# A change to a kernel

A Trainium2 kernel in raw Bass. Each change is traced through the code before it is run; then its result is given, and at the end why.

## The inputs

From the reference program:

~~~python
kernel_name = 'mk_dlrm_tower_d1_rec_r8_d5a166'
~~~

The reference program's inputs, by name, type and shape:

~~~text
dense_ctx: float32 [512, 16]
ids: int32 [512, 40]
tbl_0: float32 [125000, 64]
tbl_1: float32 [1000, 64]
tbl_2: float32 [1000, 64]
tbl_3: float32 [1250, 64]
tbl_4: float32 [1000, 64]
tbl_5: float32 [125000, 64]
tbl_6: float32 [12500, 64]
tbl_7: float32 [12500, 64]
tbl_8: float32 [12500, 64]
tbl_9: float32 [125000, 64]
tbl_10: float32 [12500, 64]
tbl_11: float32 [1000, 64]
tbl_12: float32 [1000, 64]
tbl_13: float32 [12500, 64]
tbl_14: float32 [1250, 64]
tbl_15: float32 [1250, 64]
tbl_16: float32 [1000, 64]
tbl_17: float32 [1000, 64]
tbl_18: float32 [1000, 64]
tbl_19: float32 [1250, 64]
tbl_20: float32 [12500, 64]
tbl_21: float32 [1000, 64]
tbl_22: float32 [1250, 64]
tbl_23: float32 [1250, 64]
tbl_24: float32 [1250, 64]
tbl_25: float32 [1250, 64]
tbl_26: float32 [1250, 64]
tbl_27: float32 [12500, 64]
tbl_28: float32 [1000, 64]
tbl_29: float32 [1250, 64]
tbl_30: float32 [1000, 64]
tbl_31: float32 [1000, 64]
tbl_32: float32 [1000, 64]
tbl_33: float32 [1250, 64]
tbl_34: float32 [1250, 64]
tbl_35: float32 [1250, 64]
tbl_36: float32 [1250, 64]
tbl_37: float32 [1250, 64]
tbl_38: float32 [1250, 64]
tbl_39: float32 [1000, 64]
W_top1: float32 [796, 512]
b_top1: float32 [512]
W_top2: float32 [512, 256]
b_top2: float32 [256]
W_top3: float32 [256, 1]
L0_rec_W: float32 [780, 64, 64]
~~~

## The kernel

This version passes the check below.

~~~python
from contextlib import ExitStack
import numpy as np
import concourse.bass as bass
from concourse import mybir
F32 = mybir.dt.float32
F32R = mybir.dt.float32r
I32 = mybir.dt.int32
ALU = mybir.AluOpType
ACT = mybir.ActivationFunctionType
P = 128
B, F, D = 512, 40, 64
BT = B // P
NPAIR = F // 2
ND = 16
N1, N2 = 512, 256
SEL_ROWS = 32
BANK_TILES = 64
CHUNK_STEPS = 8
SLOTS = 2 * CHUNK_STEPS
RAW, HL, STAT = 3, 2, 3
XB = 3
TR = 125
PICKED = [19, 17, 15]
UNITS = 3
UB, PB = 3, 4
ROW_GROUPS = 8
ROW_SETS = [(12, 14, 16, 18), (8, 9, 10, 11)]
ROW_FIRST_BLOCK = 9
ROW_SPACING = 4
POOL_CHUNKS_EVERY = 1
PLACE_AT_ONCE = 1
ROW_SLACK = 1
POOL_FROM, POOL_TAKES, POOL_EVERY = 66, 1, 2
class Step:
    def __init__(self, k, tiles):
        self.k, self.tiles = k, tiles
        self.group = self.i = self.w = self.pairs = None
        self.on_pool = False
def plan():
    weights, groups, earliest = [], 0, 0
    for k in reversed(range(NPAIR)):
        def pair_step(m):
            return Step(k, [(2 * k + c, (2 * m, 2 * m + 1), ("pair", m)) for c in range(2)])
        ms = [m for m in reversed(range(k + 1, NPAIR)) if k % 2 or m != k + 1]
        sets = [s for s in ROW_SETS if k <= ROW_FIRST_BLOCK and s[0] > k]
        while ms:
            n = len(weights)
            if sets and groups < ROW_GROUPS and n % CHUNK_STEPS <= ROW_SLACK and n >= earliest:
                for i, m in enumerate(sets.pop(0)):
                    ms.remove(m)
                    weights.append(pair_step(m))
                    weights[-1].group, weights[-1].i = groups, i
                for st in weights[n:]:
                    st.pairs = [s.tiles[0][2][1] for s in weights[n:]]
                groups, earliest = groups + 1, n + 4 * ROW_SPACING - 1
            else:
                kept = [m for s in sets for m in s] if groups < ROW_GROUPS else []
                m = next((m for m in ms if m not in kept), ms[0])
                sets = [s for s in sets if m not in s]
                ms.remove(m)
                weights.append(pair_step(m))
        if k % 2:
            weights.append(Step(k, [(2 * k + 1, (2 * k - 1, 2 * k), ("odd", k // 2))]))
        else:
            m = k + 1
            weights.append(Step(k, [(2 * k, (2 * m, 2 * m + 1), ("pair", m)),
                                    (2 * k + 1, (2 * k, 2 * m), ("even", k // 2))]))
    assert groups == ROW_GROUPS
    steps, rows, since = [], [], ROW_SPACING
    for w, st in enumerate(weights):
        st.w = w
        if st.group is not None:
            rows.append(st)
        else:
            steps.append(st)
            since += 1
        if rows and since >= ROW_SPACING:
            steps.append(rows.pop(0))
            since = 1
    steps += rows
    n = 0
    for s, st in enumerate(steps):
        if st.group is None and s >= POOL_FROM and all(kind[0] == "pair" for _, _, kind in st.tiles):
            st.on_pool = n % POOL_EVERY < POOL_TAKES
            n += 1
    return weights, steps
WEIGHTS, STEPS = plan()
NS = len(STEPS)
TILES = [(s, c) for s, st in enumerate(STEPS) if st.group is None for c in range(len(st.tiles))]
NT = len(TILES)
NCHUNK = NS // CHUNK_STEPS
NROWBANK = ROW_GROUPS * 16 // P
NBANK = -(-NT // BANK_TILES)
NZ = NBANK + NROWBANK
LAST = NT - (NBANK - 1) * BANK_TILES
assert NS % CHUNK_STEPS == 0 and ROW_GROUPS * 16 % P == 0 and LAST % 3 == 0
assert NT * 2 + ROW_GROUPS * 16 == F * (F - 1) // 2
def z_index(bank):
    return bank if bank < NBANK - 1 else NZ - 1
def z_place(n):
    bank, i = divmod(n, BANK_TILES)
    q, across = (i % 4, 4) if bank < NBANK - 1 else (i % 3, 3)
    return bank, q, i // across
def z_groups():
    groups, n = [], 0
    while n < NT:
        w = 4 if n // BANK_TILES < NBANK - 1 else 3
        groups.append(list(range(n, n + w)))
        n += w
    return groups
GROUPS = z_groups()
def build(nc, dense_t, ids, ids_t, tables, w_pairs, w1_main, w1_last, w1_dense, b1, w2, b2, w3, out):
    with ExitStack() as ctx:
        def sb(name, shape, dt=F32):
            return ctx.enter_context(nc.sbuf_tensor(name, shape, dt))
        def ps(name, shape):
            return ctx.enter_context(nc.psum_tensor(name, shape, F32))
        def sem(name):
            return ctx.enter_context(nc.semaphore(name))
        idx = sb("idx", [P, BT, F], I32)
        rows = sb("rows", [P, F * BT * D])
        rows_v = rows[:, :].rearrange("p (k q c d) -> p k q c d", k=NPAIR, q=BT, c=2)
        V = sb("V", [P, NPAIR, B])
        VX = sb("VX", [P, 2, B])
        xs = sb("xs", [P, 2, 2, B], F32R)
        X = sb("X", [P, XB, 2, 2, B], F32R)
        wraw = sb("wraw", [P, RAW, SLOTS * D])
        wh = sb("wh", [P, HL, SLOTS * D], F32R)
        wl = sb("wl", [P, HL, SLOTS * D], F32R)
        wst = sb("wst", [P, STAT, SLOTS, 2 * D], F32R)
        prod = sb("prod", [P, PB, 2, B])
        row_prod = sb("row_prod", [P, 2, B])
        zT = sb("zT", [P, NZ, B])
        zb = zT[:, NBANK - 1:NBANK - 1 + NROWBANK].rearrange("p n (q z) -> p n q z", q=BT)
        ident = sb("ident", [P, P])
        sel = sb("sel", [P, 2 * SEL_ROWS - 2])
        b1_sb = sb("b1_sb", [P, N1 // P])
        b2_sb = sb("b2_sb", [P, N2 // P])
        w3_sb = sb("w3_sb", [P, N2 // P])
        y_sb = sb("y_sb", [1, B])
        w1_sb = rows[:, 0:(NZ - 1) * N1].rearrange("p (k n) -> p k n", k=NZ - 1)
        w1_end = sb("w1_end", [P, N1])
        w2_sb = wraw[:, NCHUNK % RAW, :].rearrange("p (k n) -> p k n", k=N1 // P)
        assert (NZ - 1) * N1 <= 6 * 2 * BT * D and N1 // P * N2 == SLOTS * D
        rows_k = rows[:, :].rearrange("p (k n) -> p k n", k=NPAIR)
        pool_prod = [rows_k[:, 17:NPAIR:2, :], rows_k[:, 13:16:2, :], rows_k[:, 6:8, :]]
        POOL_ROWS = 6
        assert not {6, 7, 13} & {m for s in ROW_SETS for m in s} and set(range(15, NPAIR, 2)) == set(PICKED)
        h1 = prod[:, 0:2].rearrange("p a c b -> p (a c) b")
        h2 = prod[:, 2]
        PER = {k: [tables[2 * k + c].shape[0] // TR for c in range(2)] for k in PICKED}
        RMAX = max(max(v) for v in PER.values())
        assert all(tables[2 * k + c].shape[0] == TR * PER[k][c] for k in PICKED for c in range(2))
        tab = rows[:, 0:2 * 2 * RMAX * D].rearrange("p (i c n) -> p i c n", i=2, c=2)
        idb = rows[:, 2 * 2 * RMAX * D:2 * 2 * RMAX * D + 4 * B].bitcast(I32).rearrange("p (i c b) -> p i c b", i=2, c=2)
        picked_under = -(-(4 * RMAX * D + 4 * B) // (2 * BT * D))
        one = zT[:, 0:2 * UNITS, :].rearrange("p (u c) b -> p u c b", c=2)
        row0 = sb("row0", [P, 2 * len(PICKED)])
        U = [ps(f"U{i}", [P, 2, B]) for i in range(UB)]
        zp = ps("zp", [P, B])
        T = ps("T", [P, B])
        ids_in = sem("ids_in")
        small_in = sem("small_in")
        w_mlp_in = sem("w_mlp_in")
        ident0, ident_ready = sem("ident0"), sem("ident_ready")
        sel0, sel_ready = sem("sel0"), sem("sel_ready")
        w1_zeroed = sem("w1_zeroed")
        rows_in = [sem(f"rows_in{k}") for k in range(NPAIR)]
        transposed = sem("transposed")
        v_saved, t_saved = sem("v_saved"), sem("t_saved")
        vx_in = sem("vx_in")
        x_low = sem("x_low")
        x_in = [sem(f"x_in{i}") for i in range(XB)]
        row0_ready = sem("row0_ready")
        table_in = [sem(f"table_in{i}") for i in range(2)]
        one_made, one_used = sem("one_made"), sem("one_used")
        raw_in = [sem(f"raw_in{i}") for i in range(RAW)]
        w_high, w_low, pool_w_low = sem("w_high"), sem("w_low"), sem("pool_w_low")
        w_placed = sem("w_placed")
        u_done = sem("u_done")
        mult_done = sem("mult_done")
        u_copied, pool_done = sem("u_copied"), sem("pool_done")
        row_mult, row_summed = sem("row_mult"), sem("row_summed")
        r_transposed, r_saved = sem("r_transposed"), sem("r_saved")
        z_done = sem("z_done")
        z_saved = sem("z_saved")
        h_done, h_saved = sem("h_done"), sem("h_saved")
        y_done, y_saved, y_out = sem("y_done"), sem("y_saved"), sem("y_out")
        last_step_of = {st.k: s for s, st in enumerate(STEPS)}
        first_step_of = {st.k: s for s, st in reversed(list(enumerate(STEPS)))}
        sum_steps = [s for s, st in enumerate(STEPS) if st.group is None]
        row_steps = [s for s, st in enumerate(STEPS) if st.group is not None]
        pool_steps = [s for s, st in enumerate(STEPS) if st.on_pool]
        dve_steps = [s for s in sum_steps if not STEPS[s].on_pool]
        row_number = {s: i for i, s in enumerate(row_steps)}
        pool_number = {s: i for i, s in enumerate(pool_steps)}
        dve_number = {s: i for i, s in enumerate(dve_steps)}
        last_step_of_chunk = {}
        for s, st in enumerate(STEPS):
            j = st.w // CHUNK_STEPS
            last_step_of_chunk[j] = max(s, last_step_of_chunk.get(j, 0))
        place_after = {max(CHUNK_STEPS * (j - 2) + 2, last_step_of_chunk.get(j - STAT, -1) + 1): j
                       for j in range(2, NCHUNK)}
        R_AT = 8
        order = [("T", NPAIR - 1), ("T", NPAIR - 2)]
        for s, st in enumerate(STEPS):
            if s == first_step_of[st.k]:
                order.append(("B", st.k))
                if st.k >= 2:
                    order.append(("T", st.k - 2))
            order.append(("U", s))
            for bank in range(NROWBANK):
                if s == min(NS - 1, row_steps[len(row_steps) // NROWBANK * (bank + 1) - 1] + R_AT):
                    order.append(("R", bank))
        units_before, made_before, n_units, n_made = {}, {}, 0, 0
        for k in PICKED:
            units_before[k], made_before[k] = n_units, n_made
            n_units += max(PER[k])
            n_made += sum(PER[k])
        step_of_tile = [s for s, _ in TILES]
        last_tile = {}
        for n, (s, c) in enumerate(TILES):
            last_tile[s] = n
        group_of_tile = {n: g for g, tiles in enumerate(GROUPS) for n in tiles}
        last_group_of_bank = {n // BANK_TILES: g for g, tiles in enumerate(GROUPS) for n in tiles}
        Z_LAG, POOL_LAG = 2, 5
        def summed_by(x):
            g = 0
            def due(s):
                if STEPS[s].on_pool:
                    return s + POOL_LAG <= x or pool_number[s] + len(pool_prod) <= sum(n <= x for n in pool_steps)
                return s + Z_LAG <= x or dve_number[s] + PB <= sum(n <= x for n in dve_steps)
            while g < len(GROUPS) and all(due(step_of_tile[n]) for n in GROUPS[g]):
                g += 1
            return g
        def wait_u_read(engine, s):
            if s in row_number:
                engine.wait_ge(row_mult, 2 * (row_number[s] + 1))
            elif s in pool_number:
                engine.wait_ge(u_copied, pool_number[s] + 1)
            else:
                engine.wait_ge(mult_done, dve_number[s] + 1)
        pool_chunks = [j for j in range(POOL_FROM // CHUNK_STEPS + 3, NCHUNK) if j % POOL_CHUNKS_EVERY == 0]
        dve_chunks = [j for j in range(NCHUNK) if j not in pool_chunks]
        def wait_w_low(engine, j):
            if j in pool_chunks:
                engine.wait_ge(pool_w_low, pool_chunks.index(j) + 1)
            else:
                engine.wait_ge(w_low, j + 1 - sum(i <= j for i in pool_chunks))
        def wait_low_placed(engine, j):
            if j >= HL:
                engine.wait_ge(w_placed, 4 * (j - HL + 1))
        def product_buffer(s):
            if s in pool_number:
                return pool_prod[pool_number[s] % len(pool_prod)]
            return prod[:, dve_number[s] % PB]
        def wait_summed(engine, s):
            if s in pool_number:
                n, steps = pool_number[s] - len(pool_prod), pool_steps
            else:
                n, steps = dve_number[s] - PB, dve_steps
            if n >= 0:
                engine.wait_ge(z_done, group_of_tile[last_tile[steps[n]]] + 1)
        def arrival(k):
            return NPAIR - 1 - k
        block = ctx.enter_context(nc.Block())
        @block.gpsimd
        def _(pool):
            def multiply(s):
                i, m = pool_number[s], STEPS[s].tiles[0][2][1]
                pool.wait_ge(u_copied, i + 1)
                pool.tensor_tensor(product_buffer(s), product_buffer(s),
                                   V[:, m:m + 1, :].broadcast_to([P, 2, B]), ALU.mult).then_inc(pool_done, 1)
            def split_low(j):
                pool.wait_ge(w_high, j + 1)
                wait_low_placed(pool, j)
                pool.tensor_tensor(wl[:, j % HL, :], wraw[:, j % RAW, :], wh[:, j % HL, :].bitcast(F32),
                                   ALU.subtract).then_inc(pool_w_low, 1)
            pool.memset(ident[:, :], 0.0).then_inc(ident0, 1)
            pool.wait_ge(ident0, 1)
            pool.affine_select(out=ident[:, :], in_=ident[:, :], compare_op=ALU.not_equal, fill=1.0, base=0,
                               pattern=[[-1, P]], channel_multiplier=1).then_inc(ident_ready, 1)
            for i, (k, c) in enumerate((k, c) for k in PICKED for c in range(2)):
                pool.iota(row0[0:TR, i:i + 1], [[0, 1]], base=0, channel_multiplier=PER[k][c],
                          allow_small_or_imprecise_dtypes=True).then_inc(row0_ready, 1)
            pool.wait_ge(ids_in, 16)
            for k in reversed(range(NPAIR)):
                if k in PICKED:
                    continue
                if k == picked_under - 1:
                    pool.wait_ge(one_used, n_units)
                for f in (2 * k, 2 * k + 1):
                    for q in range(BT):
                        pool.indirect_dma_start(rows_v[:, k, q, f % 2, :], None, tables[f],
                                                bass.IndirectOffsetOnAxis(ap=idx[:, q, f:f + 1], axis=0)
                                                ).then_inc(rows_in[k], 16)
            pool.memset(w1_end[0:96, :], 0.0).then_inc(w1_zeroed, 1)
            for s in range(POOL_FROM, NS):
                if s in pool_number:
                    multiply(s)
                if s % CHUNK_STEPS == 0 and s // CHUNK_STEPS + 2 in pool_chunks:
                    split_low(s // CHUNK_STEPS + 2)
        @block.sync
        def _(sp):
            def load_tables(k):
                i = PICKED.index(k)
                if i >= 2:
                    sp.wait_ge(one_used, units_before[PICKED[i - 1]])
                for c in range(2):
                    sp.dma_start(tab[0:TR, i % 2, c, 0:PER[k][c] * D],
                                 tables[2 * k + c].rearrange("(p r) d -> p (r d)", p=TR)).then_inc(table_in[i % 2], 16)
                sp.dma_start(idb[0:TR, i % 2], ids_t[2 * k:2 * k + 2, :].partition_broadcast(TR)
                             ).then_inc(table_in[i % 2], 16)
            load_tables(PICKED[0])
            sp.dma_start(idx[:, :, :], ids.rearrange("(q p) f -> p q f", p=P)).then_inc(ids_in, 16)
            def load_raw(j):
                if j >= RAW:
                    wait_w_low(sp, j - RAW)
                    sp.wait_ge(w_placed, 4 * (j - RAW + 1))
                sp.dma_start(wraw[:, j % RAW, :], w_pairs[j]).then_inc(raw_in[j % RAW], 16)
            def spread_pair(k):
                a = arrival(k)
                sp.wait_ge(t_saved, a + 1)
                sp.wait_ge(x_low, a + 1)
                if a >= XB:
                    sp.wait_ge(u_done, last_step_of[k + XB] + 1)
                for c in range(2):
                    for half in range(2):
                        sp.dma_start(X[half * D:(half + 1) * D, a % XB, c].bitcast(F32),
                                     xs[c * D:(c + 1) * D, a % 2].bitcast(F32)).then_inc(x_in[a % XB], 16)
            def place_pairs(l):
                sp.wait_ge(v_saved, arrival(2 * l) + 1)
                if 2 * l + 2 < NPAIR:
                    even = next(s for s in dve_steps if STEPS[s].tiles[-1][2] == ("even", l + 1))
                    sp.wait_ge(mult_done, dve_number[even] + 1)
                for i in range(2):
                    sp.dma_start(VX[0:D, i, :], V[i * D:(i + 1) * D, 2 * l, :]).then_inc(vx_in, 16)
                    sp.dma_start(VX[D:P, i, :], V[0:D, 2 * l + 1, :]).then_inc(vx_in, 16)
            for j in range(RAW):
                load_raw(j)
            load_tables(PICKED[1])
            sp.dma_start(b1_sb[:, :], b1).then_inc(small_in, 16)
            sp.dma_start(b2_sb[:, :], b2).then_inc(small_in, 16)
            sp.dma_start(w3_sb[:, :], w3).then_inc(small_in, 16)
            sp.dma_start(zT[96:96 + ND, NZ - 1, :], dense_t).then_inc(small_in, 16)
            load_raw(RAW)
            for what, x in order:
                if what == "T":
                    if x == PICKED[1]:
                        load_tables(PICKED[2])
                    spread_pair(x)
                if what == "B" and x % 2:
                    place_pairs(x // 2)
                if what == "U" and x % CHUNK_STEPS == 0 and x // CHUNK_STEPS + RAW + 1 < NCHUNK:
                    load_raw(x // CHUNK_STEPS + RAW + 1)
            sp.wait_ge(w1_zeroed, 1)
            sp.wait_ge(transposed, NPAIR)
            sp.dma_start(w1_sb, w1_main).then_inc(w_mlp_in, 16)
            for q in range(3):
                n = 2 * LAST // 3
                sp.dma_start(w1_end[32 * q:32 * q + n, :], w1_last[q]).then_inc(w_mlp_in, 16)
            sp.dma_start(w1_end[96:96 + ND, :], w1_dense).then_inc(w_mlp_in, 16)
            wait_w_low(sp, NCHUNK - RAW)
            sp.wait_ge(w_placed, 4 * (NCHUNK - RAW + 1))
            sp.dma_start(w2_sb, w2).then_inc(w_mlp_in, 16)
            sp.wait_ge(y_saved, 1)
            sp.dma_start(out.rearrange("b o -> o b"), y_sb[0:1, :]).then_inc(y_out, 16)
            sp.wait_ge(y_out, 16)
        @block.scalar
        def _(act):
            def split_high(j):
                act.wait_ge(raw_in[j % RAW], 16 * (j // RAW + 1))
                if j >= HL:
                    wait_w_low(act, j - HL)
                nc.scalar.copy(wh[:, j % HL, :], wraw[:, j % RAW, :]).then_inc(w_high, 1)
            def place(j, i):
                q, high = i % 2, i < 2
                if i == 0 and j >= STAT:
                    act.wait_ge(u_done, last_step_of_chunk[j - STAT] + 1)
                if i == 2:
                    wait_w_low(act, j)
                half = q if high else 1 - q
                part = wraw[:, j % RAW, :] if high else wl[:, j % HL, :].bitcast(F32)
                nc.scalar.copy(wst[half * D:(half + 1) * D, j % STAT, :, q * D:(q + 1) * D],
                               part[q * D:(q + 1) * D, :].rearrange("p (t e) -> p t e", e=D)).then_inc(w_placed, 1)
            def copy_u(s):
                act.wait_ge(u_done, s + 1)
                if pool_number[s] == 0:
                    act.wait_ge(transposed, arrival(POOL_ROWS) + 1)
                wait_summed(act, s)
                nc.scalar.copy(product_buffer(s), U[s % UB][:, :, :]).then_inc(u_copied, 1)
            def save_transposes(k):
                a = arrival(k)
                act.wait_ge(transposed, a + 1)
                nc.scalar.copy(V[:, k, :], T[:, :]).then_inc(v_saved, 1)
                if a >= 2:
                    act.wait_ge(x_in[(a - 2) % XB], 64 * ((a - 2) // XB + 1))
                nc.scalar.copy(xs[:, a % 2, 0, :], T[:, :]).then_inc(t_saved, 1)
            def save_z(bank):
                act.wait_ge(z_done, last_group_of_bank[bank] + 1)
                n = P if bank < NBANK - 1 else 96
                nc.scalar.copy(zT[0:n, z_index(bank), :], zp[0:n, :]).then_inc(z_saved, 1)
            for j in range(2):
                split_high(j)
            for j in range(2):
                for i in range(4):
                    place(j, i)
            saved, placing = 0, []
            for what, x in order:
                if what == "T":
                    save_transposes(x)
                elif what == "R":
                    act.wait_ge(r_transposed, x + 1)
                    nc.scalar.copy(zT[:, NBANK - 1 + x, :], T[:, :]).then_inc(r_saved, 1)
                elif what == "U":
                    if x in pool_number:
                        copy_u(x)
                    if x % CHUNK_STEPS == 0 and x // CHUNK_STEPS + 2 < NCHUNK:
                        split_high(x // CHUNK_STEPS + 2)
                    if x in place_after:
                        placing += [(place_after[x], i) for i in range(4)]
                    for _ in range(PLACE_AT_ONCE):
                        if placing:
                            place(*placing.pop(0))
                    while saved < NBANK - 1 and last_group_of_bank[saved] < summed_by(x):
                        save_z(saved)
                        saved += 1
            while saved < NBANK:
                save_z(saved)
                saved += 1
            act.wait_ge(small_in, 64)
            for n in range(N1 // P):
                act.wait_ge(h_done, n + 1)
                nc.scalar.activation(h1[:, n, :], U[n // 2][:, n % 2, :], ACT.Relu,
                                     bias=b1_sb[:, n:n + 1]).then_inc(h_saved, 1)
            for n in range(N2 // P):
                act.wait_ge(h_done, N1 // P + n + 1)
                nc.scalar.activation(h2[:, n, :], U[2][:, n, :], ACT.Relu,
                                     bias=b2_sb[:, n:n + 1]).then_inc(h_saved, 1)
            act.wait_ge(y_done, 1)
            nc.scalar.copy(y_sb[0:1, :], T[0:1, :]).then_inc(y_saved, 1)
        @block.vector
        def _(dve):
            def split_low(j):
                dve.wait_ge(w_high, j + 1)
                wait_low_placed(dve, j)
                nc.vector.tensor_tensor(wl[:, j % HL, :], wraw[:, j % RAW, :], wh[:, j % HL, :].bitcast(F32),
                                        ALU.subtract).then_inc(w_low, 1)
            def split_pair(k):
                a = arrival(k)
                dve.wait_ge(t_saved, a + 1)
                nc.vector.tensor_tensor(xs[:, a % 2, 1, :], V[:, k, :], xs[:, a % 2, 0, :].bitcast(F32),
                                        ALU.subtract).then_inc(x_low, 1)
            def multiply_rows(s):
                st, i = STEPS[s], row_number[s]
                m, dm = st.pairs[0], st.pairs[1] - st.pairs[0]
                dve.wait_ge(u_done, s + 1)
                for q in range(2):
                    if i:
                        dve.wait_ge(row_summed, 2 * i - 1 + q)
                    nc.vector.tensor_tensor(row_prod[:, q, :].rearrange("p (k n) -> p k n", k=4),
                                            U[s % UB][:, q, :].rearrange("p (k n) -> p k n", k=4),
                                            rows_v[:, m:m + 3 * dm + 1:dm, 2 * (st.i % 2) + q].rearrange(
                                                "p k c d -> p k (c d)"), ALU.mult).then_inc(row_mult, 1)
            def sum_rows(s, q):
                st, i = STEPS[s], row_number[s]
                bank, at = divmod(16 * st.group + 8 * (st.i // 2), P)
                dve.wait_ge(row_mult, 2 * i + q + 1)
                nc.vector.tensor_reduce(zb[:, bank, 2 * (st.i % 2) + q, at:at + 8],
                                        row_prod[:, q, :].rearrange("p (n e) -> p n e", e=D),
                                        mybir.AxisListType.X, ALU.add).then_inc(row_summed, 1)
            def multiply(s):
                st = STEPS[s]
                names = [kind for _, _, kind in st.tiles]
                dve.wait_ge(u_done, s + 1)
                wait_summed(dve, s)
                pairs = [m for name, m in names if name == "pair"]
                if pairs:
                    dve.wait_ge(v_saved, arrival(min(pairs)) + 1)
                for name, l in names:
                    if name != "pair":
                        dve.wait_ge(vx_in, 64 * (NPAIR // 2 - l))
                p, u = product_buffer(s), U[s % UB]
                if len(names) == 1:
                    last = nc.vector.tensor_tensor(p[:, 0, :], u[:, 0, :], VX[:, 1, :], ALU.mult)
                elif names[1][0] == "even":
                    nc.vector.tensor_tensor(p[:, 0, :], u[:, 0, :], V[:, names[0][1], :], ALU.mult)
                    last = nc.vector.tensor_tensor(p[:, 1, :], u[:, 1, :], VX[:, 0, :], ALU.mult)
                else:
                    m = names[0][1]
                    last = nc.vector.tensor_tensor(p[:, :, :], u[:, :, :],
                                                   V[:, m:m + 1, :].broadcast_to([P, 2, B]), ALU.mult)
                last.then_inc(mult_done, 1)
            nc.vector.memset(sel[:, :], 0.0).then_inc(sel0, 1)
            dve.wait_ge(sel0, 1)
            for q in range(2):
                nc.vector.memset(sel[q * D:(q + 1) * D, SEL_ROWS - 2 + q:SEL_ROWS - 1 + q], 1.0).then_inc(sel_ready, 1)
            def select(k):
                i = PICKED.index(k)
                dve.wait_ge(table_in[i % 2], 48 * (i // 2 + 1))
                if i == 0:
                    dve.wait_ge(row0_ready, 2 * len(PICKED))
                for t in range(max(PER[k])):
                    unit = units_before[k] + t
                    if unit >= UNITS:
                        dve.wait_ge(one_used, unit - UNITS + 1)
                    for c in range(2):
                        if t < PER[k][c]:
                            nc.vector.tensor_scalar(one[0:TR, unit % UNITS, c, :], idb[0:TR, i % 2, c, :],
                                                    row0[0:TR, 2 * i + c:2 * i + c + 1], float(t),
                                                    ALU.subtract, ALU.is_equal).then_inc(one_made, 1)
            waiting, to_sum = [], []
            for what, x in order:
                if what == "T":
                    if x in PICKED:
                        select(x)
                    if x == PICKED[0]:
                        for j in range(2):
                            split_low(j)
                    waiting.append((x, 1))
                elif what == "U":
                    if x in row_number:
                        multiply_rows(x)
                    elif x in dve_number:
                        multiply(x)
                    if to_sum:
                        sum_rows(*to_sum.pop(0))
                    if x in row_number:
                        to_sum += [(x, q) for q in range(2)]
                    if x % CHUNK_STEPS == 0 and x // CHUNK_STEPS + 2 in dve_chunks:
                        split_low(x // CHUNK_STEPS + 2)
                    waiting = [(k, n - 1) for k, n in waiting]
                due = [k for k, n in waiting if n < 0 or k >= NPAIR - 2
                       or what == "U" and x == last_step_of[STEPS[x].k]]
                for k in due:
                    split_pair(k)
                waiting = [(k, n) for k, n in waiting if k not in due]
            while to_sum:
                sum_rows(*to_sum.pop(0))
        @block.tensor
        def _(pe):
            def transposes(k):
                a = arrival(k)
                if a:
                    pe.wait_ge(t_saved, a)
                if r_before[k]:
                    pe.wait_ge(r_saved, r_before[k])
                if k in PICKED:
                    for t in range(max(PER[k])):
                        unit = units_before[k] + t
                        pe.wait_ge(one_made, made_before[k] + sum(min(t + 1, r) for r in PER[k]))
                        for c in range(2):
                            if t < PER[k][c]:
                                last = nc.tensor.matmul(T[c * D:(c + 1) * D, :],
                                                        tab[0:TR, PICKED.index(k) % 2, c, t * D:(t + 1) * D],
                                                        one[0:TR, unit % UNITS, c, :],
                                                        start=t == 0, stop=t == PER[k][c] - 1)
                        last.then_inc(one_used, 1)
                        if t == max(PER[k]) - 1:
                            pe.wait_ge(one_used, unit + 1)
                            nc.tensor.nop().then_inc(transposed, 1)
                    return
                if a == 1:
                    pe.wait_ge(ident_ready, 1)
                pe.wait_ge(rows_in[k], 2 * BT * 16)
                for q in range(BT):
                    last = nc.tensor.transpose(T[:, q * P:(q + 1) * P],
                                               rows_v[:, k, q, :, :].rearrange("p c d -> p (c d)"), ident[:, :])
                last.then_inc(transposed, 1)
            def products(s):
                st = STEPS[s]
                k, a, chunk = st.k, arrival(st.k), st.w // CHUNK_STEPS
                pe.wait_ge(w_placed, 4 * (chunk + 1))
                if s == first_step_of[k]:
                    pe.wait_ge(x_in[a % XB], 64 * (a // XB + 1))
                if s >= UB:
                    wait_u_read(pe, s - UB)
                if st.group is None:
                    for c, (centre, _, _) in enumerate(st.tiles):
                        slot = 2 * (st.w % CHUNK_STEPS) + c
                        for part in range(2):
                            last = nc.tensor.matmul(U[s % UB][:, c, :], wst[:, chunk % STAT, slot, :],
                                                    X[:, a % XB, centre % 2, part, :], start=part == 0, stop=part == 1)
                else:
                    c = st.i // 2
                    first = 2 * ((st.w - st.i) % CHUNK_STEPS) + c
                    for i in range(2):
                        q = 2 * (st.i % 2) + i
                        for part in range(2):
                            last = nc.tensor.matmul(U[s % UB][:, i, :], X[:, a % XB, c, part, q * P:(q + 1) * P],
                                                    wst[:, chunk % STAT, first:first + 7:2, :],
                                                    start=part == 0, stop=part == 1)
                last.then_inc(u_done, 1)
            def transpose_rows(bank):
                pe.wait_ge(row_summed, 2 * len(row_steps) // NROWBANK * (bank + 1))
                pe.wait_ge(t_saved, t_before[bank])
                if bank:
                    pe.wait_ge(r_saved, bank)
                for q in range(BT):
                    last = nc.tensor.transpose(T[:, q * P:(q + 1) * P], zb[:, bank, q, :], ident[:, :])
                last.then_inc(r_transposed, 1)
            t_before, r_before, n_t, n_r = {}, {}, 0, 0
            for what, x in order:
                if what == "T":
                    r_before[x] = n_r
                    n_t += 1
                elif what == "R":
                    t_before[x] = n_t
                    n_r += 1
            def sums(g):
                tiles = GROUPS[g]
                bank = tiles[0] // BANK_TILES
                of_dve = [dve_number[step_of_tile[n]] for n in tiles if step_of_tile[n] in dve_number]
                of_pool = [pool_number[step_of_tile[n]] for n in tiles if step_of_tile[n] in pool_number]
                if of_dve:
                    pe.wait_ge(mult_done, max(of_dve) + 1)
                if of_pool:
                    pe.wait_ge(pool_done, max(of_pool) + 1)
                if g == 0:
                    pe.wait_ge(sel_ready, 2)
                if tiles[0] % BANK_TILES == 0 and bank:
                    pe.wait_ge(z_saved, bank)
                for n in tiles:
                    _, q, r = z_place(n)
                    s, c = TILES[n]
                    of_quadrant = [m for m in range(bank * BANK_TILES, min(NT, (bank + 1) * BANK_TILES))
                                   if z_place(m)[1] == q]
                    last = nc.tensor.matmul(zp[SEL_ROWS * q:SEL_ROWS * (q + 1), :],
                                            sel[:, SEL_ROWS - 2 - 2 * r:2 * SEL_ROWS - 2 - 2 * r],
                                            product_buffer(s)[:, c, :], start=n == of_quadrant[0],
                                            stop=n == of_quadrant[-1])
                last.then_inc(z_done, 1)
            g = 0
            for what, x in order:
                if what == "T":
                    transposes(x)
                elif what == "U":
                    products(x)
                    while g < summed_by(x):
                        sums(g)
                        g += 1
                elif what == "R":
                    transpose_rows(x)
            while g < len(GROUPS):
                sums(g)
                g += 1
            pe.wait_ge(w_mlp_in, 16 * 6)
            pe.wait_ge(small_in, 64)
            pe.wait_ge(z_saved, NBANK - 1)
            pe.wait_ge(r_saved, NROWBANK)
            for s in range(NS - UB, NS):
                wait_u_read(pe, s)
            for n in range(N1 // P):
                for b in range(NZ - 1):
                    nc.tensor.matmul(U[n // 2][:, n % 2, :], w1_sb[:, b, n * P:(n + 1) * P], zT[:, b, :],
                                     start=b == 0, stop=False)
            pe.wait_ge(z_saved, NBANK)
            for n in range(N1 // P):
                nc.tensor.matmul(U[n // 2][:, n % 2, :], w1_end[0:96 + ND, n * P:(n + 1) * P],
                                 zT[0:96 + ND, NZ - 1, :], start=False, stop=True).then_inc(h_done, 1)
            for n in range(N2 // P):
                for b in range(N1 // P):
                    if n == 0:
                        pe.wait_ge(h_saved, b + 1)
                    last = nc.tensor.matmul(U[2][:, n, :], w2_sb[:, b, n * P:(n + 1) * P], h1[:, b, :],
                                            start=b == 0, stop=b == N1 // P - 1)
                last.then_inc(h_done, 1)
            pe.wait_ge(t_saved, NPAIR)
            for b in range(N2 // P):
                pe.wait_ge(h_saved, N1 // P + b + 1)
                last = nc.tensor.matmul(T[0:1, :], w3_sb[:, b:b + 1], h2[:, b, :], start=b == 0,
                                        stop=b == N2 // P - 1)
            last.then_inc(y_done, 1)
def laid_out(inputs):
    W = np.asarray(inputs["L0_rec_W"])
    number = {pair: n for n, pair in enumerate(zip(*np.triu_indices(F, k=1)))}
    zeros = np.zeros((D, D), W.dtype)
    w = [[[zeros, zeros] for _ in range(SLOTS)] for _ in range(NCHUNK)]
    product = {}
    for st in WEIGHTS:
        for c, (centre, partners, _) in enumerate(st.tiles):
            for q, j in enumerate(partners):
                p = number[(min(centre, j), max(centre, j))]
                w[st.w // CHUNK_STEPS][2 * (st.w % CHUNK_STEPS) + c][q] = W[p] if centre < j else W[p].T
                product[st.w, c, q] = p
    w_pairs = np.array(w).transpose(0, 2, 3, 1, 4).reshape(NCHUNK, P, SLOTS * D)
    W1 = np.asarray(inputs["W_top1"])
    main = np.zeros((NZ - 1, P), np.int64)
    last = np.zeros((3, 2 * LAST // 3), np.int64)
    for n, (s, c) in enumerate(TILES):
        bank, q, r = z_place(n)
        for half in range(2):
            if bank < NBANK - 1:
                main[bank, SEL_ROWS * q + 2 * r + half] = product[STEPS[s].w, c, half]
            else:
                last[q, 2 * r + half] = product[STEPS[s].w, c, half]
    for st in WEIGHTS:
        if st.group is not None:
            for c in range(2):
                for half in range(2):
                    bank, at = divmod(16 * st.group + 8 * c + 2 * st.i + half, P)
                    main[NBANK - 1 + bank, at] = product[st.w, c, half]
    W2 = np.asarray(inputs["W_top2"])
    return {
        "dense_t": np.asarray(inputs["dense_ctx"]).T,
        "ids": np.asarray(inputs["ids"]),
        "ids_t": np.asarray(inputs["ids"]).T,
        **{f"tbl_{f}": np.asarray(inputs[f"tbl_{f}"]) for f in range(F)},
        "w_pairs": w_pairs,
        "w1_main": W1[main].transpose(1, 0, 2),
        "w1_last": W1[last],
        "w1_dense": W1[F * (F - 1) // 2:],
        "b1": np.asarray(inputs["b_top1"]).reshape(N1 // P, P).T,
        "w2": W2.reshape(N1 // P, P, N2).transpose(1, 0, 2),
        "b2": np.asarray(inputs["b_top2"]).reshape(N2 // P, P).T,
        "w3": np.asarray(inputs["W_top3"]).reshape(N2 // P, P).T,
    }
def kernel(**inputs):
    import concourse.bacc as bacc
    from concourse.bass_utils import run_bass_kernel_spmd
    nc = bacc.Bacc("TRN2", target_bir_lowering=False, num_devices=1)
    arrays, aps = {}, {}
    for name, a in laid_out(inputs).items():
        a = np.ascontiguousarray(a)
        arrays[f"in_{name}"] = a
        aps[name] = nc.dram_tensor(f"in_{name}", a.shape, mybir.dt.from_np(a.dtype), kind="ExternalInput").ap()
    out = nc.dram_tensor("out_y", (B, 1), F32, kind="ExternalOutput").ap()
    tables = [aps.pop(f"tbl_{f}") for f in range(F)]
    build(nc, tables=tables, out=out, **aps)
    r = run_bass_kernel_spmd(nc, [arrays], core_ids=[0])
    return r.results[0]["out_y"]
~~~

## The check

Each version is built for the chip and then run in the instruction-level simulator with its race detector on. The run must end, and the outputs must be finite and agree with the reference within bounds. A version can fail by a data race, a semaphore race, a deadlock, NaN or inf, wrong values, a read of memory that it has not written, or a refusal by the build. The simulator fills memory that was never written with NaN and refuses most reads of bytes that still belong to an earlier tile.

## Change 1, to the kernel above

~~~diff
--- before.py
+++ after.py
@@ -23,13 +23,13 @@
 PICKED = [19, 17, 15]
 UNITS = 3
 UB, PB = 3, 4
-ROW_GROUPS = 8
+ROW_GROUPS = 16
 ROW_SETS = [(12, 14, 16, 18), (8, 9, 10, 11)]
 ROW_FIRST_BLOCK = 9
-ROW_SPACING = 4
+ROW_SPACING = 2
 POOL_CHUNKS_EVERY = 1
 PLACE_AT_ONCE = 1
-ROW_SLACK = 1
+ROW_SLACK = 4
 POOL_FROM, POOL_TAKES, POOL_EVERY = 66, 1, 2
 class Step:
     def __init__(self, k, tiles):
~~~

### Trace

1. Hunk, line by line.
 - `ROW_GROUPS` 8 to 16: touches `plan()`, `NROWBANK`, `NT`, `NBANK`, `NZ`, `zT`/`zb`, the "R" events and the row semaphores.
 - `ROW_SPACING` 4 to 2: touches `earliest` and how often row steps enter `STEPS`, hence `row_prod`, `row_mult`, `row_summed`.
 - `ROW_SLACK` 1 to 4: touches where in a chunk of 8 weights a group may begin, hence the `wst` slots read by row matmuls.

2. Shapes. `NS` stays 2*(1+3+...+19) = 200, so `NCHUNK` = 25. `NT` = (780-256)/2 = 262, `NBANK` = 5, `LAST` = 262-256 = 6, `NROWBANK` = 2, `NZ` = 7. Before the change these were 326, 6, 6, 1 and 7. All module asserts hold. `zT` and `w1_sb` keep their sizes, so space does not change, and `zb` is now `zT[:, 4:6]`.

3. Does `assert groups == ROW_GROUPS` hold? Block k=9 starts at weight 50. Group starts by hand: 50 (k=9), 64 (k=8), 72 and 80 (k=7), 88 (k=6; the second set is lost there because 93 % 8 = 5), 98 and 105 (k=5), 113 and 120 (k=4), 128 and 136 (k=3), 145 and 152 (k=2), 162 and 169 (k=1), 184 (k=0). That is 16 groups, so the assert passes.

4. Can a group cross a chunk with slack 4? A start with n % 8 = 4 would use weights 4..7 of the chunk. `first + 7` then reaches at most 2*4+1+7 = 16 as an exclusive bound, and `SLOTS` is 16. The slice stays inside `wst`.

5. Row placement with spacing 2. At weight 50 `since` is large, so step 50 is row 0 and `since = 1`. Weights 51, 52 and 53 are rows and stay queued. Weight 54 is plain and becomes step 51, `since` becomes 2, and `rows.pop(0)` gives step 52 as row 1. Weight 55 becomes step 53 and row 2 becomes step 54. Row steps therefore lie two apart.

6. Does the vector queue keep up with one row every two steps? Per "U" event it issues, in order: `multiply_rows(x)` or `multiply(x)`; then `if to_sum: sum_rows(*to_sum.pop(0))`; then, for a row, `to_sum += [(x, q) for q in range(2)]`.
 - U50: `multiply_rows(50)` has i = 0, so no wait on `row_summed`. `to_sum` is empty, then becomes (50,0), (50,1).
 - U51: `multiply(51)`, then `sum_rows(50,0)`, which brings `row_summed` to 1.
 - U52: `multiply_rows(52)` has i = 1. For q = 0 it waits for `2 * i - 1 + q` = 1, which is met. For q = 1 it waits for 2.

7. Who could raise `row_summed` to 2? The only increment is in `sum_rows`, on this same vector stream. The call `sum_rows(50,1)` is popped only after `multiply_rows(52)` has been issued in full. The Trainium skill states that each engine has its own instruction stream, and that ScalarE and VectorE queues are strict FIFO, so the later reduction cannot overtake the wait. `row_summed` stays at 1 and the wait never ends.

8. Could an "R" or "T" event between U50 and U52 drain the list? The vector loop has no "R" branch, and "T" only calls `select`, `split_low` and appends to `waiting`. The final `while to_sum` comes after the loop. Nothing drains it. With spacing 4, row 1 would be at step 54, and U51 and U52 would already have issued both sums. That is the margin the change removes.

9. Are the rest of the engines stuck too? PE needs `wait_u_read` for step 52 before products(55), namely `row_mult` >= 4. It reaches only 3, so PE stops, and then ACT and SP stop at later counts.

10. Something earlier? Steps 0 to 49 contain no rows, and the plan there is unchanged. `zT[:, 4:6]` also backs `one` (units 0..2 cover indices 0..5), but the picked pairs 19, 17, 15 are transposed long before U50, and the vector write to `zb` follows `u_done` of step 50. PE issues that step after those selection matmuls, and its matmuls complete in program order. This closes.

11. Other places. `pool_prod` uses pairs 17/19, 13/15 and 6/7, none of them in `ROW_SETS`. `first_step_of[8]` is step 61, so T6 precedes the first pool step at 66 or later. Neither gives an earlier fault.

12. Weighing. The build-time asserts pass and shapes are legal. The vector engine's second multiply of row 1, at step 52, waits for a sum placed behind it on its own queue. This is certain on every schedule and comes before any later suspicion. The forecast is a deadlock.

Verdict before the run: it deadlocks (chance of passing: 2 in 100).

### Result

The version deadlocked.

~~~text
DeadlockException: Deadlock detected!
simulate(): machine quiescent with 22 timeline(s) still parked — deadlock:
  core 0 I-1011: parked on SemWait { wait: SyncWait { sync_type: semaphore, id: 148, ant_name: Some("u_done"), wait_mode: sem_ge_imm, wait_value: Some(57), wait_reg: None }, receive_overhead_ns: 8 }
  core 0 I-1662: parked on SemWait { wait: SyncWait { sync_type: semaphore, id: 153, ant_name: Some("row_summed"), wait_mode: sem_ge_imm, wait_value: Some(2), wait_reg: None }, receive_overhead_ns: 7 }
  core 0 I-3070: parked on SemWait { wait: SyncWait { sync_type: semaphore, id: 152, ant_name: Some("row_mult"), wait_mode: sem_ge_imm, wait_value: Some(4), wait_reg: None }, receive_overhead_ns: 29 }
[cut]
~~~

## Trying a fix

Steps 6 to 8 found this: I-1662 is the wait for `row_summed` 2, I-3070 the wait for `row_mult` 4. Both sums of a row must be issued before the next `multiply_rows`; draining `to_sum` there keeps `ROW_SPACING = 2` and also covers adjacent rows.

~~~diff
--- before.py
+++ after.py
@@ -521,4 +521,6 @@
                 elif what == "U":
                     if x in row_number:
+                        while to_sum:
+                            sum_rows(*to_sum.pop(0))
                         multiply_rows(x)
                     elif x in dve_number:
~~~

Both earlier sums now precede every later row multiply on the vector queue, so each `row_summed` wait counts increments already issued; every sum still waits for its own `row_mult`. The risk is a fault hidden behind step 52: delayed rows crossing blocks 4 and 3, the second row bank, or placement. By hand, chunk 15 ends at step 128 and its slot is refilled from step 130, which fits. A pass is likely. Chance of passing: 88 in 100.

The patched version passed the check.

The run confirms that the drained queue frees the wait and that nothing behind it fails the check; the patched version was not run on a chip. It cures the fault and keeps all three changed constants. The cause's "Both sums of a row must be issued before the next `multiply_rows`" is too strict: the q = 0 multiply needs only the first sum. Only that small freedom of order is given up. No other place needs mending.

## Why change 1 failed

The rule comes from the code: row number i, from 1 on, waits for `2 * i - 1 + q` on `row_summed`, so its two multiplies need 2i - 1 and 2i earlier sums on the same vector stream. One sum per "U" event supplied them because `ROW_SPACING = 4` left three events between rows. A chip would hang too: each engine has its own instruction stream, the Trainium skill's overview says, and an increment behind its own wait never arrives.

The trace in hindsight. The forecast was right and the cause is the real one. Steps 5 to 7 decided it, and step 9 agrees with the message.

One side remark is false. Step 8 says '"T" only calls `select`, `split_low` and appends to `waiting`'. The `due` loop follows every event, so T19 and T18 also call `split_pair`; it issues no sum, so the finding stands.

The recount of step 3 gives the same 16 group starts, but its reason for the lost set in block 6 is incomplete. After the group at 88 `earliest` is 95, so `n >= earliest` refuses 92, which the slack allows (92 % 8 = 4), and would refuse 93 at any slack. The first result settles that the build's asserts pass and that nothing stops the run earlier. The patched version ran past step 52 with the same constants and passed, so the doubts closed in steps 4, 10 and 11 hid no fault that the check finds.

To carry over. When a change moves steps closer together, count how many queued follow-up instructions the engine issues between two of them, and check that every semaphore value awaited that the same stream must supply comes from an instruction issued earlier on it.
